# A change to a kernel

A Trainium2 kernel in raw Bass. Each change is traced through the code before it is run; then its result is given, and at the end why.

## The kernel

This version passes the check below. Parts that the changes do not touch are left out, as marked.

~~~python
from contextlib import ExitStack
# ... lines 2 to 7 stand in the diff
ALU = mybir.AluOpType
ACT = mybir.ActivationFunctionType
AX_X = mybir.AxisListType.X
P = 128
B, S, D = 2, 1024, 256
T = B * S
NT = T // P
KD = D // P
CH = 512
NCH = T // CH
TPC = CH // P
TPB = S // P
FU = 512
UNIT = KD * FU * 2 + FU // P * D
# ... lines 22 to 30 left out
def build(nc, a, out):
    ctx = ExitStack()
    with ctx:
        def sb(name, shape, dt=F32, on=ctx):
            return on.enter_context(nc.sbuf_tensor("sb_" + name, shape, dt))
        def sem(name):
            return nc.alloc_semaphore(name=name)
# ... lines 38 to 40 left out
        rows2_in, rows2_out = scratch("rows2_in", SLOT_TILES2 * P), scratch("rows2_out", SLOT_TILES2 * P)
        rows3_in, rows3_out = scratch("rows3_in", E3 * CAP), scratch("rows3_out", E3 * CAP)
        xtok = sb("xtok", [P, NT, D])
        ctok = sb("ctok", [P, NT, D])
# ... lines 45 to 51 stand in the diff
        iota_e = sb("iota_e", [P, E0])
        condT = sb("condT", [P, KD, B])
        psum = ctx.enter_context(nc.psum_tensor("ps", [P, 8, 512], F32))
        def stage_load():
            loaded, cleared, made, zeroed = sem("ld_in"), sem("ld_cleared"), sem("ld_made"), sem("ld_zeroed")
# ... lines 57 to 85 left out
        def stage_to_features(tag, tok, feat):
            turned, used = sem(tag + "_turned"), sem(tag + "_used")
# ... lines 88 to 106 left out
        def stage_to_tokens(tag, feat, tok):
            turned = sem(tag + "_turned")
            with nc.Block() as block:
                @block.tensor
                def _(pe):
                    for b in range(8):
                        for q in range(2):
                            for k in range(KD):
                                t0 = (2 * b + q) * P
# ... lines 116 to 128 left out
        def stage_l0_cond():
            with ExitStack() as own:
                w = sb("l0c_w", [P, KD, D], on=own)
                w2 = sb("l0c_w2", [P, KD, D], on=own)
# ... lines 133 to 136 left out
                loaded, order, squares, norm, root, demod, folded, done = (
                    sem("l0c_" + n) for n in ("loaded", "order", "squares", "norm", "root", "demod", "folded", "done"))
                with nc.Block() as block:
# ... lines 140 to 143 left out
                    def _(dve):
# ... lines 145 to 148 left out
                        dve.tensor_tensor(w2[:], w[:], w[:], ALU.mult).then_inc(squares, 1)
# ... lines 150 to 159 left out
                        for n in range(8):
                            dve.wait_ge(done, n + 1)
                            b, c, o = n // 4, n // 2 % 2, n % 2
                            t0 = b * S + c * CH
                            dve.tensor_scalar(fc[:, o, t0:t0 + CH], psum[:, n, :], d[:, o, b:b + 1], None, ALU.mult)
# ... lines 165 to 169 left out
                    def _(pe):
                        pe.wait_ge(squares, 1)
                        for o in range(KD):
                            for k in range(KD):
                                last = pe.matmul(psum[:, 0, o * B:(o + 1) * B], w2[:, k, o * P:(o + 1) * P],
# ... lines 175 to 178 left out
                        for n in range(8):
                            b, c, o = n // 4, n // 2 % 2, n % 2
                            t0 = b * S + c * CH
                            for k in range(KD):
# ... lines 183 to 228 stand in the diff
                                    pe.wait_ge(added, 2 * (n - 1) + half + 1)
# ... lines 230 to 260 stand in the diff
                                to = acc[:, c * TPC + 2 * half:c * TPC + 2 * half + 2, :].rearrange("p i d -> p (i d)")
                                if u == 0:
                                    ins = dve.tensor_copy(to, psum[:, 4 + half, :])
# ... lines 264 to 277 stand in the diff
                        for r in range(2):
# ... lines 279 to 304 stand in the diff
                            for half in range(2):
                                if not first:
                                    pe.wait_ge(added, 16 * i + 2 * m + half - 1)
# ... lines 308 to 345 stand in the diff
                                    if not (first and m < NCH):
                                        dve.wait_ge(added, 16 * i + 2 * (m - NCH) + half + 1)
                                    for q in range(2):
                                        t = c * TPC + 2 * half + q
                                        ins = dve.scalar_tensor_tensor(
                                            out=acc[:, t, :], in0=psum[:, 4 + half, q * D:(q + 1) * D],
# ... lines 352 to 360 stand in the diff
            for i in range(NT):
                parts = [(feat[:, k, i * P:(i + 1) * P], wr[:, k, :]) for k in range(KD)]
                if extra is not None:
                    parts += [(extra[:, k, i // TPB, :], wr[:, KD + k, :]) for k in range(KD)]
                for n, (x, w) in enumerate(parts):
                    last = pe.matmul(psum[:, 0, i * E:(i + 1) * E], x, w, start=(n == 0), stop=(n == len(parts) - 1))
# ... lines 367 to 384 left out
        def stage_slots(tag, onehots, E, tiles, slots, tile_expert, last_tile):
            K = len(onehots)
            N = K * T
            with ExitStack() as own:
# ... lines 389 to 396 left out
                turned, copied, iotas, counted, started, ended, cols, order, experts = (
                    sem(f"{tag}_{n}") for n in ("turned", "copied", "iotas", "counted", "started", "ended", "cols",
                                                "order", "experts"))
                G = N // CH
                with nc.Block() as block:
# ... lines 402 to 427 left out
                    def _(act):
                        for g in range(G):
                            act.wait_ge(turned, g + 1)
                            act.copy(ohT[:, g * CH:(g + 1) * CH], psum[0:E, g % 4, :]).then_inc(copied, 1)
# ... lines 432 to 454 left out
        def stage_scatter(tag, rows, table, slots, K, bound=None):
            sent = sem(tag + "_sent")
# ... lines 457 to 465 left out
        def stage_gather(tag, table, slots, bufs, bound=None):
            got = sem(tag + "_got")
# ... lines 468 to 479 left out
        def stage_sorted_glu(tag, tiles, halves, weights, tile_expert, last_tile, rows_in, rows_out):
            NE = weights.shape[0]
            ring = 4 // halves
            F = halves * FU
            NF = F // P
            W = halves * UNIT
            with ExitStack() as own:
                r_in = sb(tag + "_rin", [P, 2, D], on=own)
                rT = sb(tag + "_rT", [P, 2, KD, P], on=own)
                sg = sb(tag + "_sg", [P, halves, FU], on=own)
                h = sb(tag + "_h", [P, halves, FU], on=own)
                hT = sb(tag + "_hT", [P, halves, FU], on=own)
                r_out = sb(tag + "_rout", [P, 2, D], on=own)
# ... lines 493 to 499 stand in the diff
                src = rows_in.rearrange("(j p) d -> j p d", p=P)
                dst = rows_out.rearrange("(j p) d -> j p d", p=P)
                with nc.Block() as block:
                    @block.sync
                    def _(sp):
                        def load(e, r, place, first):
                            if not first:
                                sp.wait_ge(down, sp.value_load(last_tile[0:1, bass.ds(e - ring, 1)], min_val=1,
                                                               max_val=tiles + 1))
                            sp.dma_start(wring[:, place, :], weights[bass.ds(e, 1)].rearrange("e p n -> p (e n)")
                                         ).then_inc(w_in[r], 16)
                        for place in range(ring):
# ... lines 512 to 514 left out
                        with sp.Fori(1, NE // ring) as i:
                            for place in range(ring):
                                e = ring * i + place
# ... lines 518 to 533 left out
                    def wgate(place, k, v):
                        return wring[:, place, k * F + v * FU:k * F + (v + 1) * FU].rearrange("p s n -> p (s n)")
                    def wup(place, k, v):
                        return wring[:, place, (KD + k) * F + v * FU:(KD + k) * F + (v + 1) * FU].rearrange("p s n -> p (s n)")
                    def wdown(place, f):
                        return wring[:, place, 2 * KD * F + f * D:2 * KD * F + (f + 1) * D].rearrange("p s n -> p (s n)")
                    @block.tensor
                    def _(pe):
# ... lines 542 to 548 left out
                        def turn_hidden(j):
                            for v in range(halves):
                                pe.wait_ge(hidden, j * halves + v + 1)
# ... lines 552 to 556 left out
                        def down_product(j, first=False):
# ... lines 558 to 564 left out
                            last.then_inc(down, 1)
                        def tile(i, r, first=False, second=False, last_tile=False):
# ... lines 567 to 583 left out
                            for v in range(halves):
                                if not first:
                                    pe.wait_ge(hidden, (j - 1) * halves + v + 1)
# ... lines 587 to 648 left out
                    def _(dve):
                        def multiply(j, first):
                            for v in range(halves):
                                dve.wait_ge(up, j * halves + v + 1)
                                dve.wait_ge(silu, j * halves + v + 1)
                                if not first:
                                    dve.wait_ge(hid_t, (j - 1) * halves + v + 1)
                                dve.tensor_tensor(h[:, v, :], sg[:, v, :], psum[:, 2 + v, :], ALU.mult).then_inc(hidden, 1)
# ... lines 657 to 669 left out
        def stage_l0_route(own, rows):
            E = E0
            wr = sb("r0_w", [P, KD, E], on=own)
            L = sb("r0_L", [P, NT, E], on=own)
# ... lines 674 to 735 left out
        def stage_l1_project(w5, U, hm, differ):
            q = acc[:].rearrange("p i d -> p (i d)").rearrange("p (o t) -> p o t", o=KD)
            WQ, WK, WT = 0, 1, 3
            with ExitStack() as own:
# ... lines 740 to 745 left out
                part = sb("l1_part", [P, KD, B, 2], on=own)
# ... lines 747 to 846 left out
        def stage_l1_attend(U):
            with ExitStack() as own:
# ... lines 849 to 861 left out
                half = S // 2
# ... lines 863 to 978 left out
        def stage_l1_gating(rw, shared=None):
# ... lines 980 to 984 left out
            with ExitStack() as own:
# ... lines 986 to 991 left out
                L, tmp, oh1, oh2, gated = (sb(tag + "" + m, [P, n, E], on=own) for m in ("L", "tmp", "oh1", "oh2", "gated"))
                top, small = (sb(tag + "" + m, [P, n], on=own) for m in ("top", "small"))
                loaded, sq, done, order, roots, rooted, shifted, expd = (
                    sem(tag + m) for m in ("loaded", "sq", "done", "order", "roots", "rooted", "shifted", "expd"))
                with nc.Block() as block:
# ... lines 997 to 1028 left out
                    def _(dve):
# ... lines 1030 to 1047 left out
                        link(dve.tensor_tensor(L[:], L[:], gb[:].unsqueeze(1).to_broadcast([P, n, E]), ALU.subtract))
                        pick(dve, link, L[:], top[:], oh1[:], tmp[:], small[:], E, n)
                        link(dve.scalar_tensor_tensor(out=gated[:], in0=oh1[:], scalar=-1e30, in1=L[:],
                                                      op0=ALU.mult, op1=ALU.add))
                        pick(dve, link, gated[:], small[:], oh2[:], tmp[:], top[:], E, n)
                        link(dve.tensor_tensor(oh1[:], oh1[:], oh2[:], ALU.add))
                        link(dve.tensor_scalar(gated[:], L[:], 0.0, None, ALU.max))
                        link(dve.tensor_scalar(L[:], gated[:], 0.0, None, ALU.is_gt))
# ... lines 1056 to 1059 left out
                        link(dve.tensor_reduce(top[:], gated[:], AX_X, ALU.max))
                        dve.tensor_tensor(tmp[:], gated[:], over_e(top[:], E), ALU.subtract).then_inc(shifted, 1)
                        dve.wait_ge(expd, 1)
                        link(dve.tensor_tensor(tmp[:], tmp[:], L[:], ALU.mult))
# ... lines 1064 to 1070 stand in the diff
            with nc.Block() as block:
                @block.sync
                def _(sp):
                    sp.dma_start(w, a["l1_qkv"]).then_inc(loaded, 16)
                @block.tensor
                def _(pe):
                    def expert(e, first):
                        for i in range(NT):
                            if not (first and i < 4):
                                pe.wait_ge(added, NT * e + i - 3)
                            for k in range(KD):
                                last = pe.matmul(psum[:, i % 4, 0:C3], fc[:, k, i * P:(i + 1) * P],
                                                 w[:, bass.ds(e, 1), k, :].rearrange("p e c -> p (e c)"),
                                                 start=(k == 0), stop=(k == KD - 1))
                            last.then_inc(done, 1)
                    pe.wait_ge(loaded, 16)
                    expert(0, True)
                    with pe.Fori(1, E1) as e:
                        expert(e, False)
                @block.vector
                def _(dve):
                    dve.memset(qkv[:], 0.0).then_inc(cleared, 1)
                    dve.wait_ge(cleared, 1)
                    def expert(e, first):
                        for i in range(NT):
                            dve.wait_ge(done, NT * e + i + 1)
                            if not first:
                                dve.wait_ge(added, NT * (e - 1) + i + 1)
                            dve.scalar_tensor_tensor(out=qkv[:, i, :], in0=psum[:, i % 4, 0:C3],
                                                     scalar=rw[:, i, bass.ds(e, 1)], in1=qkv[:, i, :],
                                                     op0=ALU.mult, op1=ALU.add).then_inc(added, 1)
                    expert(0, True)
                    with dve.Fori(1, E1) as e:
                        expert(e, False)
        def stage_l1_causal(qkv, aoT, rinv):
            qk = acc[:].rearrange("p i d -> p (i d)").rearrange("p (o t) -> p o t", o=2)
            scale = float(H1) ** -0.5
            with ExitStack() as own:
# ... lines 1109 to 1114 left out
                cleared, cmd, td, tc, sd, scaled, sc2, maxd, negd, expd, ptd, ptc, pvd, pvc = (
                    sem("c1_" + n) for n in ("cleared", "cmd", "td", "tc", "sd", "scaled", "sc2", "maxd", "negd", "expd",
                                             "ptd", "ptc", "pvd", "pvc"))
                with nc.Block() as block:
# ... lines 1119 to 1164 left out
                    def _(act):
                        for n in range(8):
                            act.wait_ge(td, n + 1)
                            act.copy(qk[:, n // NCH, n % NCH * CH:(n % NCH + 1) * CH], psum[:, n % 2, :]).then_inc(tc, 1)
                        for n in range(NT):
# ... lines 1170 to 1174 left out
                            act.copy(aoT[:, n * P:(n + 1) * P], psum[:, 4 + n % 2, 0:P]).then_inc(pvc, 1)
                    @block.vector
                    def _(dve):
# ... lines 1178 to 1194 left out
                        for n in range(NT):
# ... lines 1196 to 1199 left out
                            if n >= 2:
                                dve.wait_ge(pvd, n - 1)
                            dve.tensor_copy(pT[:, n % 2, 0:w], psum[:, 2:4, :].rearrange("p c t -> p (c t)")[:, 0:w]
# ... lines 1203 to 1209 stand in the diff
                @block.sync
                def _(sp):
                    sp.dma_start(w, a["l1_o"]).then_inc(loaded, 16)
                @block.tensor
                def _(pe):
                    def expert(e, first):
                        for i in range(NT):
                            if not (first and i < 4):
                                pe.wait_ge(added, NT * e + i - 3)
                            pe.matmul(psum[:, i % 4, 0:D], aoT[:, i * P:(i + 1) * P],
                                      w[:, bass.ds(e, 1), :].rearrange("p e c -> p (e c)"),
                                      start=True, stop=True).then_inc(done, 1)
                    pe.wait_ge(loaded, 16)
                    expert(0, True)
                    with pe.Fori(1, E1) as e:
                        expert(e, False)
                @block.vector
                def _(dve):
                    dve.tensor_tensor(rw[:], rw[:], over_e(rinv[:], E1), ALU.mult).then_inc(ready, 1)
                    dve.wait_ge(ready, 1)
                    def expert(e, first):
                        for i in range(NT):
                            dve.wait_ge(done, NT * e + i + 1)
                            if not first:
                                dve.wait_ge(added, NT * (e - 1) + i + 1)
                            dve.scalar_tensor_tensor(out=xtok[:, i, :], in0=psum[:, i % 4, 0:D],
                                                     scalar=rw[:, i, bass.ds(e, 1)], in1=xtok[:, i, :],
                                                     op0=ALU.mult, op1=ALU.add).then_inc(added, 1)
                    expert(0, True)
                    with dve.Fori(1, E1) as e:
# ... lines 1240 to 1246 stand in the diff
            c = sb("f1_c", [P, KD, B], on=outer)
            rw = sb("f1_rw", [P, B, E1], on=outer)
            wloaded = sem("f1_wloaded")
            with ExitStack() as own:
# ... lines 1251 to 1261 left out
                loaded, lims, sd, maxd, expd, pd, pc, zd, zc, ztd, ztc, ohd, od, cd, order = (
                    sem("f1_" + n) for n in ("loaded", "lims", "sd", "maxd", "expd", "pd", "pc", "zd", "zc", "ztd", "ztc",
# ... lines 1264 to 1354 left out
            with ExitStack() as own:
# ... lines 1356 to 1360 left out
                vd, avd, outd, spread, turned, order = (
                    sem("f1_" + n) for n in ("vd", "avd", "outd", "spread", "turned", "order2"))
                with nc.Block() as block:
# ... lines 1364 to 1383 left out
                    def _(dve):
# ... lines 1385 to 1399 left out
                        for b in range(B):
                            dve.wait_ge(turned, b + 1)
                            half = xtok[:, b * TPB:(b + 1) * TPB, :]
                            dve.tensor_tensor(half, half, psum[:, 2 + b, 0:D].unsqueeze(1).to_broadcast([P, TPB, D]),
                                              ALU.add)
        def with_own_semaphores(part, *given):
# ... lines 1406 to 1410 left out
        def layer1():
            with ExitStack() as own:
# ... lines 1413 to 1419 left out
                def all_rows_masked_alike():
                    with ExitStack() as outer:
                        stage_l1_same_rows(outer, w5, U, hm)
                def any_mask():
                    stage_rows_times("v1", fx, w5[:, 2, :, :], ctok)
                    stage_l1_attend(U)
                    stage_to_features("o1", acc, fc)
# ... lines 1427 to 1440 stand in the diff
                with nc.If(count == 0):
                    with_own_semaphores(all_rows_masked_alike)
                with nc.Else():
                    with_own_semaphores(any_mask)
                nc.end_all_ifs()
        def stage_sigmoid_top2(tag, router, bias, gates):
            E = E2
            with ExitStack() as own:
# ... lines 1449 to 1453 left out
                loaded, spread, done, sig, order = (sem(f"{tag}_{n}") for n in ("loaded", "spread", "done", "sig", "order"))
# ... lines 1455 to 1490 left out
        def stage_softmax_route(tag, own, E, router, picks):
# ... lines 1492 to 1496 left out
            loaded, done, shifted, expd, order = (sem(f"{tag}_{n}") for n in ("loaded", "done", "shifted", "expd", "order"))
            with nc.Block() as block:
# ... lines 1499 to 1510 left out
                def _(dve):
# ... lines 1512 to 1515 left out
                    dve.tensor_tensor(pr[:], tmp[:], over_e(small[:], E), ALU.subtract).then_inc(shifted, 1)
# ... lines 1517 to 1604 left out
        def stage_capacity_experts():
            NF = 4
            W = KD * FU + NF * D
            R2 = CAP - P
            with ExitStack() as own:
# ... lines 1610 to 1620 left out
                rows_t, rows_c, up, hidden, down, outc = (
# ... lines 1622 to 1821 left out
~~~

## The check

Each version is built for the chip and then run in the instruction-level simulator with its race detector on. The run must end, and the outputs must be finite and agree with the reference within bounds. A version can fail by a data race, a semaphore race, a deadlock, NaN or inf, wrong values, a read of memory that it has not written, or a refusal by the build. The simulator fills memory that was never written with NaN and refuses most reads of bytes that still belong to an earlier tile. The race detector takes semaphore waits and drains, with what follows from them, as order. Queue order serves between TensorE's matmuls and transposes, except in the row-tile case below; on another engine it does not order a compute instruction's write after an earlier compute instruction's read, whatever the distance. It also counts as data races, when nothing orders them, two engines on one PSUM bank and 32-partition quadrant, reads included; two matmuls from different row tiles of one tiling mode into one bank and quadrant; and two Pool instructions in which different Q7 cores both read or both write the same 16 partitions, the cores being counted from each operand's start partition. A wait on an engine's compute instruction covers its earlier compute instructions. Most reads of SBUF or PSUM bytes last written under another tensor's name are refused, padding included.

## Change 1, to the kernel above

~~~diff
--- before.py
+++ after.py
@@ -2,6 +2,7 @@
 import concourse.bass as bass
 from concourse import mybir
 F32 = mybir.dt.float32
+F32R = mybir.dt.float32r
 I32 = mybir.dt.int32
 U32 = mybir.dt.uint32
 U8 = mybir.dt.uint8
@@ -45,7 +46,6 @@
         acc = sb("acc", [P, NT, D])
         fx = sb("fx", [P, KD, T])
         fc = sb("fc", [P, KD, T])
-        wbuf = sb("wbuf", [P, 2, 2 * UNIT])
         ident = sb("ident", [P, P])
         tri = sb("tri", [P, P])
         ones = sb("ones", [P, P])
@@ -183,46 +183,58 @@
                                 last = pe.matmul(psum[:, n, :], wb[:, b, k, o * P:(o + 1) * P],
                                                  fx[:, k, t0:t0 + CH], start=(k == 0), stop=(k == KD - 1))
                             last.then_inc(done, 1)
+        def matmul_split(pe, to, w, x, start, stop):
+            pe.matmul(to, w[0], x[0], start=start, stop=False)
+            pe.matmul(to, w[0], x[1], start=False, stop=False)
+            return pe.matmul(to, w[1], x[0], start=False, stop=stop)
         def stage_glu(tag, feat, units):
             NU = units.shape[0]
             N = NU * NCH
             NF = FU // P
             with ExitStack() as own:
                 sg = sb(tag + "_sg", [P, 2, CH], on=own)
-                h = sb(tag + "_h", [P, 2, NF, CH], on=own)
+                product = sb(tag + "_product", [P, 2, CH], on=own)
+                wbuf = sb(tag + "_wbuf", [P, NU, UNIT], on=own)
+                ws = sb(tag + "_ws", [P, 2, UNIT], F32R, on=own)
+                fs = sb(tag + "_fs", [P, 2, 2, KD, CH], F32R, on=own)
+                hs = sb(tag + "_hs", [P, 2, 2, NF, CH], F32R, on=own)
                 loaded = [sem(f"{tag}_w{u}") for u in range(NU)]
-                both, gated, hidden, down, added = (sem(f"{tag}_{n}") for n in ("both", "gated", "hidden", "down", "added"))
+                whigh, wsplit, fhigh, fsplit, both, gated, multiplied, high, hidden, down, added = (
+                    sem(f"{tag}_{n}") for n in ("whigh", "wsplit", "fhigh", "fsplit", "both", "gated", "multiplied",
+                                                "high", "hidden", "down", "added"))
                 with nc.Block() as block:
                     @block.sync
                     def _(sp):
                         for u in range(NU):
                             sp.dma_start(wbuf[:, u, 0:UNIT], units[u]).then_inc(loaded[u], 16)
-                    def wgate(u, k, f):
-                        return wbuf[:, u, k * FU + f * P:k * FU + (f + 1) * P]
-                    def wup(u, k, f):
-                        return wbuf[:, u, (KD + k) * FU + f * P:(KD + k) * FU + (f + 1) * P]
-                    def wdown(u, f):
-                        return wbuf[:, u, 2 * KD * FU + f * D:2 * KD * FU + (f + 1) * D]
+                    UP_END = 2 * KD * FU
+                    parts = [(0, UP_END), (UP_END, UNIT)]
+                    def wgate(k, f):
+                        return [ws[:, part, k * FU + f * P:k * FU + (f + 1) * P] for part in range(2)]
+                    def wup(k, f):
+                        return [ws[:, part, (KD + k) * FU + f * P:(KD + k) * FU + (f + 1) * P] for part in range(2)]
+                    def wdown(f):
+                        return [ws[:, part, UP_END + f * D:UP_END + (f + 1) * D] for part in range(2)]
                     @block.tensor
                     def _(pe):
                         def gate_up(n):
                             u, c = n // NCH, n % NCH
                             if c == 0:
-                                pe.wait_ge(loaded[u], 16)
+                                pe.wait_ge(wsplit, 2 * u + 1)
+                            pe.wait_ge(fsplit, n + 1)
                             for f in range(NF):
                                 m = n * NF + f
                                 if m >= 2:
-                                    pe.wait_ge(hidden, m - 1)
+                                    pe.wait_ge(multiplied, m - 1)
                                 for j, w in enumerate((wgate, wup)):
                                     for k in range(KD):
-                                        last = pe.matmul(psum[:, m % 2 * 2 + j, :], w(u, k, f),
-                                                         feat[:, k, c * CH:(c + 1) * CH],
-                                                         start=(k == 0), stop=(k == KD - 1))
+                                        last = matmul_split(pe, psum[:, m % 2 * 2 + j, :], w(k, f),
+                                                            [fs[:, n % 2, part, k, :] for part in range(2)],
+                                                            k == 0, k == KD - 1)
                                 last.then_inc(both, 1)
-                        gate_up(0)
-                        for n in range(N):
-                            if n + 1 < N:
-                                gate_up(n + 1)
+                        def down_all(n):
+                            if n % NCH == 0:
+                                pe.wait_ge(wsplit, 2 * (n // NCH) + 2)
                             pe.wait_ge(hidden, NF * (n + 1))
                             for half in range(2):
                                 if n >= 1:
@@ -230,31 +242,76 @@
                                 for q in range(2):
                                     for f in range(NF):
                                         t0 = (2 * half + q) * P
-                                        last = pe.matmul(psum[:, 4 + half, q * D:(q + 1) * D],
-                                                         h[:, n % 2, f, t0:t0 + P], wdown(n // NCH, f),
-                                                         start=(f == 0), stop=(f == NF - 1))
+                                        last = matmul_split(pe, psum[:, 4 + half, q * D:(q + 1) * D],
+                                                            [hs[:, n % 2, part, f, t0:t0 + P] for part in range(2)],
+                                                            wdown(f), f == 0, f == NF - 1)
                                 last.then_inc(down, 1)
+                        gate_up(0)
+                        for n in range(N):
+                            if n + 1 < N and (n + 1) % NCH:
+                                gate_up(n + 1)
+                            down_all(n)
+                            if n + 1 < N and (n + 1) % NCH == 0:
+                                gate_up(n + 1)
                     @block.scalar
                     def _(act):
+                        def weights_high(u):
+                            act.wait_ge(loaded[u], 16)
+                            if u:
+                                act.wait_ge(down, 2 * NCH * u)
+                            for lo, hi in parts:
+                                act.copy(ws[:, 0, lo:hi], wbuf[:, u, lo:hi]).then_inc(whigh, 1)
+                        def features_high(n):
+                            if n >= 2:
+                                act.wait_ge(both, NF * (n - 1))
+                            c = n % NCH
+                            act.copy(fs[:, n % 2, 0, :, :], feat[:, :, c * CH:(c + 1) * CH]).then_inc(fhigh, 1)
+                        def hidden_high(m):
+                            n, f = m // NF, m % NF
+                            if n >= 2 and f == 0:
+                                act.wait_ge(down, 2 * (n - 1))
+                            act.wait_ge(multiplied, m + 1)
+                            act.copy(hs[:, n % 2, 0, f, :], product[:, m % 2, :]).then_inc(high, 1)
+                        features_high(0)
+                        weights_high(0)
                         for m in range(N * NF):
+                            n, f = m // NF, m % NF
+                            if f == 0 and n and n % NCH == 0:
+                                hidden_high(m - 1)
+                                weights_high(n // NCH)
+                            if f == 0 and n + 1 < N:
+                                features_high(n + 1)
                             act.wait_ge(both, m + 1)
                             if m >= 2:
-                                act.wait_ge(hidden, m - 1)
+                                act.wait_ge(multiplied, m - 1)
                             act.activation(sg[:, m % 2, :], psum[:, m % 2 * 2, :], ACT.Silu).then_inc(gated, 1)
+                            if m and not (f == 0 and n % NCH == 0):
+                                hidden_high(m - 1)
+                        hidden_high(N * NF - 1)
                     @block.vector
                     def _(dve):
-                        def multiply(n):
-                            if n >= 2:
-                                dve.wait_ge(down, 2 * (n - 1))
-                            for f in range(NF):
-                                m = n * NF + f
-                                dve.wait_ge(gated, m + 1)
-                                dve.tensor_tensor(h[:, n % 2, f, :], sg[:, m % 2, :], psum[:, m % 2 * 2 + 1, :],
-                                                  ALU.mult).then_inc(hidden, 1)
-                        multiply(0)
-                        for n in range(N):
-                            if n + 1 < N:
-                                multiply(n + 1)
+                        def weights_low(u):
+                            for q, (lo, hi) in enumerate(parts):
+                                dve.wait_ge(whigh, 2 * u + q + 1)
+                                dve.tensor_tensor(ws[:, 1, lo:hi], wbuf[:, u, lo:hi], ws[:, 0, lo:hi],
+                                                  ALU.subtract).then_inc(wsplit, 1)
+                        def features_low(n):
+                            dve.wait_ge(fhigh, n + 1)
+                            c = n % NCH
+                            dve.tensor_tensor(fs[:, n % 2, 1, :, :], feat[:, :, c * CH:(c + 1) * CH],
+                                              fs[:, n % 2, 0, :, :], ALU.subtract).then_inc(fsplit, 1)
+                        def multiply(m):
+                            dve.wait_ge(gated, m + 1)
+                            if m >= 2:
+                                dve.wait_ge(hidden, m - 1)
+                            dve.tensor_tensor(product[:, m % 2, :], sg[:, m % 2, :], psum[:, m % 2 * 2 + 1, :],
+                                              ALU.mult).then_inc(multiplied, 1)
+                        def hidden_low(m):
+                            dve.wait_ge(high, m + 1)
+                            parity, f = m // NF % 2, m % NF
+                            dve.tensor_tensor(hs[:, parity, 1, f, :], product[:, m % 2, :], hs[:, parity, 0, f, :],
+                                              ALU.subtract).then_inc(hidden, 1)
+                        def add(n):
                             u, c = n // NCH, n % NCH
                             for half in range(2):
                                 dve.wait_ge(down, 2 * n + half + 1)
@@ -264,14 +321,38 @@
                                 else:
                                     ins = dve.tensor_tensor(to, psum[:, 4 + half, :], to, ALU.add)
                                 ins.then_inc(added, 1)
+                        features_low(0)
+                        weights_low(0)
+                        for m in range(N * NF):
+                            n, f = m // NF, m % NF
+                            new_unit = f == 0 and n and n % NCH == 0
+                            if new_unit:
+                                hidden_low(m - 1)
+                                add(n - 1)
+                                weights_low(n // NCH)
+                            if f == 0 and n + 1 < N:
+                                features_low(n + 1)
+                            multiply(m)
+                            if m and not new_unit:
+                                hidden_low(m - 1)
+                            if f == NF - 1 and n % NCH:
+                                add(n - 1)
+                        hidden_low(N * NF - 1)
+                        add(N - 1)
         def stage_gelu_experts(tag, feat, experts, gates, scale_before, scale_after):
             NF = 2
             W = KD * NF * P + NF * D
             NE = experts.shape[0]
             with ExitStack() as own:
                 h = sb(tag + "_h", [P, 2, NF, CH], on=own)
+                hs = sb(tag + "_hs", [P, 2, 2, NF, CH], F32R, on=own)
+                fs = sb(tag + "_fs", [P, 2, KD, T], F32R, on=own)
+                wbuf = sb(tag + "_wbuf", [P, 2, W], on=own)
+                ws = sb(tag + "_ws", [P, 2, 2, W], F32R, on=own)
                 loaded = [sem(f"{tag}_w{r}") for r in range(2)]
-                up, hidden, down, added, scaled = (sem(f"{tag}_{n}") for n in ("up", "hidden", "down", "added", "scaled"))
+                whigh, wsplit, fhigh, fsplit, up, raw, high, hidden, down, added, scaled = (
+                    sem(f"{tag}_{n}") for n in ("whigh", "wsplit", "fhigh", "fsplit", "up", "raw", "high", "hidden",
+                                                "down", "added", "scaled"))
                 with nc.Block() as block:
                     @block.sync
                     def _(sp):
@@ -279,26 +360,35 @@
                             sp.dma_start(wbuf[:, r, 0:W], experts[r]).then_inc(loaded[r], 16)
                         with sp.Fori(1, NE // 2) as i:
                             for r in range(2):
-                                sp.wait_ge(down, 8 * (2 * i + r - 1))
+                                sp.wait_ge(wsplit, 2 * i + r - 1)
                                 sp.dma_start(wbuf[:, r, 0:W], experts[bass.ds(2 * i + r, 1)].rearrange("e p n -> p (e n)")
                                              ).then_inc(loaded[r], 16)
                     def w1(r, k, f):
-                        return wbuf[:, r, k * NF * P + f * P:k * NF * P + (f + 1) * P]
+                        return [ws[:, r, part, k * NF * P + f * P:k * NF * P + (f + 1) * P] for part in range(2)]
                     def w2(r, f):
-                        return wbuf[:, r, KD * NF * P + f * D:KD * NF * P + (f + 1) * D]
+                        return [ws[:, r, part, KD * NF * P + f * D:KD * NF * P + (f + 1) * D] for part in range(2)]
+                    def pairs(pair, engine):
+                        pair(0, True, False)
+                        with engine.Fori(1, NE // 2 - 1) as i:
+                            pair(i, False, False)
+                        pair(NE // 2 - 1, False, True)
+                    def expert_to_split(m, last):
+                        return {1: (1, 1), 5: None if last else (2, 0)}.get(m)
                     @block.tensor
                     def _(pe):
                         def up_part(i, m, first):
                             r, c = m // NCH, m % NCH
                             if c == 0:
-                                pe.wait_ge(loaded[r], 16 * (i + 1))
+                                pe.wait_ge(wsplit, 2 * i + r + 1)
+                            if first and r == 0:
+                                pe.wait_ge(fsplit, c + 1)
                             for f in range(NF):
-                                if not first:
-                                    pe.wait_ge(hidden, 16 * i + 2 * m + f - 3)
+                                if not (first and m < 2):
+                                    pe.wait_ge(raw, 16 * i + 2 * m + f - 3)
                                 for k in range(KD):
-                                    last = pe.matmul(psum[:, (2 * m + f) % 4, :], w1(r, k, f),
-                                                     feat[:, k, c * CH:(c + 1) * CH],
-                                                     start=(k == 0), stop=(k == KD - 1))
+                                    last = matmul_split(pe, psum[:, (2 * m + f) % 4, :], w1(r, k, f),
+                                                        [fs[:, part, k, c * CH:(c + 1) * CH] for part in range(2)],
+                                                        k == 0, k == KD - 1)
                                 last.then_inc(up, 1)
                         def down_part(i, m, first):
                             pe.wait_ge(hidden, 16 * i + 2 * m + 2)
@@ -308,38 +398,65 @@
                                 for q in range(2):
                                     for f in range(NF):
                                         t0 = (2 * half + q) * P
-                                        last = pe.matmul(psum[:, 4 + half, q * D:(q + 1) * D],
-                                                         h[:, m % 2, f, t0:t0 + P], w2(m // NCH, f),
-                                                         start=(f == 0), stop=(f == NF - 1))
+                                        last = matmul_split(pe, psum[:, 4 + half, q * D:(q + 1) * D],
+                                                            [hs[:, m % 2, part, f, t0:t0 + P] for part in range(2)],
+                                                            w2(m // NCH, f), f == 0, f == NF - 1)
                                 last.then_inc(down, 1)
-                        def pair(i, first):
+                        def pair(i, first, last):
                             up_part(i, 0, first)
                             for m in range(2 * NCH):
                                 if m + 1 < 2 * NCH:
-                                    up_part(i, m + 1, first and m + 1 < 2)
+                                    up_part(i, m + 1, first)
                                 down_part(i, m, first and m == 0)
-                        pair(0, True)
-                        with pe.Fori(1, NE // 2) as i:
-                            pair(i, False)
+                        pairs(pair, pe)
                     @block.scalar
                     def _(act):
-                        def pair(i, first):
+                        def weights_high(i, e, r):
+                            act.wait_ge(loaded[r], 16 * (i + e // 2 + 1))
+                            act.copy(ws[:, r, 0, :], wbuf[:, r, 0:W]).then_inc(whigh, 1)
+                        def pair(i, first, last):
                             for m in range(2 * NCH):
+                                split = expert_to_split(m, last)
+                                if split:
+                                    if not (first and m == 1):
+                                        act.wait_ge(down, 16 * i + 2 * m - 2)
+                                    weights_high(i, *split)
                                 for f in range(NF):
                                     act.wait_ge(up, 16 * i + 2 * m + f + 1)
                                     if not (first and m < 2):
+                                        act.wait_ge(hidden, 16 * i + 2 * m + f - 3)
+                                    act.activation(h[:, m % 2, f, :], psum[:, (2 * m + f) % 4, :],
+                                                   ACT.Gelu).then_inc(raw, 1)
+                                    if not (first and m < 2):
                                         act.wait_ge(down, 16 * i + 2 * m - 2)
-                                    act.activation(h[:, m % 2, f, :], psum[:, (2 * m + f) % 4, :],
-                                                   ACT.Gelu).then_inc(hidden, 1)
-                        pair(0, True)
-                        with act.Fori(1, NE // 2) as i:
-                            pair(i, False)
+                                    act.wait_ge(raw, 16 * i + 2 * m + f + 1)
+                                    act.copy(hs[:, m % 2, 0, f, :], h[:, m % 2, f, :]).then_inc(high, 1)
+                        weights_high(0, 0, 0)
+                        for c in range(NCH):
+                            act.copy(fs[:, 0, :, c * CH:(c + 1) * CH], feat[:, :, c * CH:(c + 1) * CH]).then_inc(fhigh, 1)
+                        pairs(pair, act)
                     @block.vector
                     def _(dve):
+                        def weights_low(i, e, r):
+                            dve.wait_ge(whigh, 2 * i + e + 1)
+                            dve.tensor_tensor(ws[:, r, 1, :], wbuf[:, r, 0:W], ws[:, r, 0, :],
+                                              ALU.subtract).then_inc(wsplit, 1)
+                        weights_low(0, 0, 0)
+                        for c in range(NCH):
+                            dve.wait_ge(fhigh, c + 1)
+                            dve.tensor_tensor(fs[:, 1, :, c * CH:(c + 1) * CH], feat[:, :, c * CH:(c + 1) * CH],
+                                              fs[:, 0, :, c * CH:(c + 1) * CH], ALU.subtract).then_inc(fsplit, 1)
                         dve.tensor_scalar(acc[:], acc[:], scale_before, None, ALU.mult).then_inc(scaled, 1)
                         dve.wait_ge(scaled, 1)
-                        def pair(i, first):
+                        def pair(i, first, last):
                             for m in range(2 * NCH):
+                                split = expert_to_split(m, last)
+                                if split:
+                                    weights_low(i, *split)
+                                for f in range(NF):
+                                    dve.wait_ge(high, 16 * i + 2 * m + f + 1)
+                                    dve.tensor_tensor(hs[:, m % 2, 1, f, :], h[:, m % 2, f, :], hs[:, m % 2, 0, f, :],
+                                                      ALU.subtract).then_inc(hidden, 1)
                                 r, c = m // NCH, m % NCH
                                 for half in range(2):
                                     dve.wait_ge(down, 16 * i + 2 * m + half + 1)
@@ -352,9 +469,7 @@
                                             scalar=gates[:, t, bass.ds(2 * i + r, 1)], in1=acc[:, t, :],
                                             op0=ALU.mult, op1=ALU.add)
                                     ins.then_inc(added, 1)
-                        pair(0, True)
-                        with dve.Fori(1, NE // 2) as i:
-                            pair(i, False)
+                        pairs(pair, dve)
                         dve.wait_ge(added, 8 * NE)
                         dve.tensor_scalar(ctok[:], acc[:], scale_after, None, ALU.mult)
         def logits_on_pe(pe, feat, wr, E, extra=None):
@@ -493,7 +608,7 @@
                 w_in = [sem(f"{tag}_w_in{r}") for r in range(2)]
                 x_in = [sem(f"{tag}_x_in{r}") for r in range(2)]
                 stored = [sem(f"{tag}_stored{r}") for r in range(2)]
-                wring = wbuf[:].rearrange("p r n -> p (r n)").rearrange("p (s n) -> p s n", s=ring)
+                wring = sb(tag + "_wring", [P, ring, W], on=own)
                 rows_t, rows_c, gate, silu, up, hidden, hid_t, hid_c, down, outc = (
                     sem(f"{tag}_{n}") for n in ("rows_t", "rows_c", "gate", "silu", "up", "hidden",
                                                 "hid_t", "hid_c", "down", "outc"))
@@ -1064,7 +1179,7 @@
                         link(dve.tensor_reduce(small[:], tmp[:], AX_X, ALU.add))
                         link(dve.reciprocal(small[:], small[:]))
                         dve.tensor_tensor(rw[:], tmp[:], over_e(small[:], E), ALU.mult)
-        def stage_l1_qkv(rw, qkv):
+        def stage_l1_qkv(wbuf, rw, qkv):
             C3 = 3 * H1
             w = wbuf[:].rearrange("p r n -> p (r n)").rearrange("p (e k c) -> p e k c", e=E1, k=KD)
             loaded, cleared, done, added = (sem("q1_" + n) for n in ("loaded", "cleared", "done", "added"))
@@ -1203,7 +1318,7 @@
                                             ).then_inc(ptc, 1)
                         dve.wait_ge(expd, NT)
                         dve.reciprocal(rinv[:], sums[:])
-        def stage_l1_out(rw, rinv, aoT):
+        def stage_l1_out(wbuf, rw, rinv, aoT):
             w = wbuf[:, 0, 0:E1 * D].rearrange("p (e c) -> p e c", c=D)
             loaded, ready, done, added = (sem("o1_" + n) for n in ("loaded", "ready", "done", "added"))
             with nc.Block() as block:
@@ -1240,7 +1355,7 @@
                         expert(e, False)
         def stage_l1_same_rows(outer, w5, U, hm):
             WV, WO = 2, 4
-            w = wbuf[:].rearrange("p r n -> p (r n)")
+            w = sb("f1_wbuf", [P, 4 * UNIT], on=outer)[:]
             wv = w[:, 0:E1 * KD * H1].rearrange("p (e k c) -> p e k c", e=E1, k=KD)
             wo = w[:, E1 * KD * H1:E1 * (KD * H1 + D)].rearrange("p (e c) -> p e c", c=D)
             cb = sb("f1_cb", [P, KD, B, P], on=outer)
@@ -1427,14 +1542,15 @@
                     stage_rows_times("w1", fc, w5[:, 4, :, :], ctok)
                     stage_to_features("b1", ctok, fc)
                     with ExitStack() as own2:
+                        wbuf = sb("l1_wbuf", [P, 2, 2 * UNIT], on=own2)
                         rw = sb("l1_rw", [P, NT, E1], on=own2)
                         rinv = sb("l1_rinv", [P, NT], on=own2)
                         qkv = sb("l1_qkv", [P, NT, 3 * H1], on=own2)
                         aoT = fx[:, 0, :]
                         stage_l1_gating(rw)
-                        stage_l1_qkv(rw, qkv)
+                        stage_l1_qkv(wbuf, rw, qkv)
                         stage_l1_causal(qkv, aoT, rinv)
-                        stage_l1_out(rw, rinv, aoT)
+                        stage_l1_out(wbuf, rw, rinv, aoT)
                     stage_to_features("a2", xtok, fx)
                 with_own_semaphores(projections)
                 count = nc.values_load(differ[0:1, 0:1], min_val=0, max_val=S * S)
~~~

### Trace

1. The hunks in order.
- `F32R` is added. The global `wbuf` (`[P, 2, 2*UNIT]`) goes.
- `matmul_split` issues three matmuls in place of one.
- `stage_glu`: new `product`, `wbuf`, `ws`, `fs`, `hs`; semaphores `whigh`, `wsplit`, `fhigh`, `fsplit`, `multiplied`, `high`; new orders on PE, ACT and DVE. PSUM banks 0-3 and 4-5 stay.
- `stage_gelu_experts`: split `hs`, `fs`, `ws`, own `wbuf`; loops become `pairs`.
- `stage_sorted_glu`: `wring` is its own tensor. The layer-1 stages take `wbuf` as an argument or allocate `f1_wbuf`.

2. Space. UNIT = 2\*512\*2 + 4\*256 = 3072. The five persistent tensors take 5\*16384 = 81920 bytes per partition, `ident`, `tri`, `ones` 1536, and `iota_e`, `condT` little. The old `wbuf[:, u, 0:UNIT]` had two places, so NU is at most 2. GLU: sg 4096, product 4096, wbuf 24576, ws 24576, fs 16384, hs 32768, together 106496. The total is about 190000 bytes, 185.6 KiB, against about 208 KiB usable, as the Trainium skill's SBUF page gives it. GELU: 8192+16384+32768+8192+16384 = 81920, smaller. `wring` is ring\*W = 4\*UNIT = 48 KiB, the size removed. `l1_wbuf` and `f1_wbuf` are 48 KiB too. Outer tensors live around the GLU call are not printed; about 22 KiB remains for them.

3. Accumulation in `matmul_split`. Only the first product carries `start`, and only when k or f is 0; the other two pass `start=False`. In bank 4+half, q=0 is complete before q=1 starts and clears the bits, and clearing leaves data. The second group uses other columns. Sums are right: high·high, high·low, low·high, with low·low dropped, a tiny term. Both operands are F32R, output fp32 within one bank (512 columns, or 256 at q\*D). The DVE subtractions have both inputs in SBUF at partition 0, so no quadrant mismatch. `product` and `h` are fp32 in SBUF.

4. GLU, PE order with NCH=4, NF=4: G0, G1, D0, G2, D1, G3, D2, D3, G4, G5, D4 and on. Is a gate bank rewritten early? m uses banks m%2\*2 and +1; `pe.wait_ge(multiplied, m - 1)` means multiply(m-2) is done, which waited `gated` m-1, so ACT's read is done as well.

5. GLU, `fs`. features_high(2) runs at m=4 and waits `both` ≥ 4: G0 has finished, and G0 waited `fsplit` ≥ 1, so DVE's read of the high half is finished. features_high(4) at m=12 waits `both` ≥ 12, i.e. G2, the last user of slot 0. features_low waits `fhigh` n+1 and inherits that order. PE reads after `fsplit` n+1.

6. GLU, `product` and `sg`. multiply(m) overwrites product[m%2]; its readers are hidden_high(m-2) and hidden_low(m-2). `dve.wait_ge(hidden, m - 1)` covers the second, which waited `high` m-1 for the first. hidden_low(m-2) was issued in iteration m-1, so the wait can be met. At m=16 the early hidden_low(15) takes `hidden` to 16, and multiply(17) needs 16. `sg` is guarded by `multiplied` m-1 on ACT.

7. GLU, `hs`. hidden_high(8), issued at m=9, waits `down` ≥ 2: D0 is finished, and D0 waited `hidden` ≥ 4, so DVE's reads of slot 0 are covered. For f=1..3 the wait stands earlier in ACT's stream. hidden_low(8) follows `high` ≥ 9, behind that wait. Its own read of `product` is ordered because ACT waited `multiplied` m+1 before `high`.

8. GLU, the unit change. ACT at m=16: hidden_high(15), then `loaded[1]` and `down` ≥ 8. DVE at m=16: hidden_low(15) makes `hidden` 16, add(3) waits `down` 7, 8. PE D3 needs `hidden` 16 and `added` 5 and 6; add(2) ran at m=15. So D3 runs, `down` is 8, ACT copies the weights, DVE splits them, `wsplit` 3 releases G4. `fsplit` 5 came at m=12. Could D3 be stuck behind G4? No: PE leaves G4 until after `down_all(3)`. Overwriting `ws` is safe since D3 follows G0-G3. D4 needs `wsplit` 4.

9. GLU, adds. add(0), add(1), add(2) at m=7, 11, 15, add(3) at 16, none at 19, add(4) at 23, then 27, 31, and add(7) last. D5 needs `added` 9, 10, from m=23; ACT's hidden_high(24), at m=25, needs `down` ≥ 10, i.e. D4. D4 needs `hidden` 20, given at m=20. The cycle does not close. The read of `acc` in unit 1 is ordered through `down`, PE having waited `added` 2(n-1)+half+1.

10. GELU, weights. Experts are split in the order 0, then 1 at m=1, 2 at m=5, so `wsplit` counts experts. The loader waits 2i+r-1: for i=1, r=0 that is 1, expert 0 read by both ACT and DVE. ACT waits loaded[r] ≥ 16(i+e//2+1): e=2 gives 16(i+2), the second load into place 0 when i=0. No two loads share `loaded[r]` in flight. `ws` place 0 is rewritten after `down` ≥ 16i+8, m=3 finished; place 1 at m=1 after `down` ≥ 16i. With `last`, m=5 splits nothing, so no load is missing.

11. GELU, progress at m=5: D3 needs up(4) first, which needs `wsplit` 2i+2 (given at m=1) and `raw` 16i+5, 16i+6 (chunk 2). D3 needs `hidden` 16i+8 and `added` 16i+5, 16i+6. All precede ACT's wait at m=5. Pair i+1's first up part needs `wsplit` 2i+3, split at m=5 of pair i. No circle.

12. GELU, buffers. Bank g%4 with g=2m+f: the wait for `raw` 16i+g-3 is the Gelu of g-4. First pair, m<2 uses banks 0-3 fresh; m=2 waits for 1. `h`: `hidden` 16i+2m+f-3 is the low split of m-2. `hs`: `down` 16i+2m-2 is chunk m-2, for i=1, m=0 the value 14. ACT's copy of its own Gelu waits `raw`. `fs` is written once, `fsplit` c+1 read in the first expert. Final `added` 8\*NE holds. For small NE the middle `Fori` could be empty; E2 is not printed.

13. `wring` as its own tensor: is any part read unwritten? Each place is filled by `load` over all W columns. `l1_wbuf` is filled whole by the `l1_qkv` load before `stage_l1_out` loads its part, same name. The body lines that load `f1_wbuf` are left out; its size is unchanged.

14. Semaphores: GLU gains 6 names per call and GELU 6, against the 256 on the core, of which some are reserved. The whole count is not printed and cannot be formed.

15. Weighing. No fault follows from the printed lines. The riskiest new access is the overwrite of `ws` at the unit change, closed by `act.wait_ge(down, 2 * NCH * u)` with G4 placed after D3. Remaining doubt sits in how the builder takes F32R operands and in the unseen semaphore total. The forecast is a pass.

Verdict before the run: it passes the check (chance of passing: 80 in 100).

### Result

The version passed the check.

## Why change 1 passed

A near version deadlocked:

~~~text
DeadlockException: Deadlock detected!
simulate(): machine quiescent with 31 timeline(s) still parked — deadlock:
  core 0 I-1036: parked on SemWait { wait: SyncWait { sync_type: semaphore, id: 136, ant_name: Some("g0_down"), wait_mode: sem_ge_imm, wait_value: Some(2), wait_reg: None }, receive_overhead_ns: 4 }
  core 0 I-1128: parked on SemWait { wait: SyncWait { sync_type: semaphore, id: 136, ant_name: Some("g0_down"), wait_mode: sem_ge_imm, wait_value: Some(1), wait_reg: None }, receive_overhead_ns: 7 }
[cut]
~~~

From that version to this one (the hunks that bear on the fault; 8 others are left out):

~~~diff
--- before.py
+++ after.py
@@ -196,7 +195,8 @@
                 sg = sb(tag + "_sg", [P, 2, CH], on=own)
                 product = sb(tag + "_product", [P, 2, CH], on=own)
+                wbuf = sb(tag + "_wbuf", [P, NU, UNIT], on=own)
                 ws = sb(tag + "_ws", [P, 2, UNIT], F32R, on=own)
                 fs = sb(tag + "_fs", [P, 2, 2, KD, CH], F32R, on=own)
-                hs = sb(tag + "_hs", [P, 2, NF, CH], F32R, on=own)
+                hs = sb(tag + "_hs", [P, 2, 2, NF, CH], F32R, on=own)
                 loaded = [sem(f"{tag}_w{u}") for u in range(NU)]
                 whigh, wsplit, fhigh, fsplit, both, gated, multiplied, high, hidden, down, added = (
@@ -244,5 +244,5 @@
                                         t0 = (2 * half + q) * P
                                         last = matmul_split(pe, psum[:, 4 + half, q * D:(q + 1) * D],
-                                                            [hs[:, part, f, t0:t0 + P] for part in range(2)],
+                                                            [hs[:, n % 2, part, f, t0:t0 + P] for part in range(2)],
                                                             wdown(f), f == 0, f == NF - 1)
                                 last.then_inc(down, 1)
@@ -269,8 +269,8 @@
                         def hidden_high(m):
                             n, f = m // NF, m % NF
-                            if n and f == 0:
-                                act.wait_ge(down, 2 * n)
+                            if n >= 2 and f == 0:
+                                act.wait_ge(down, 2 * (n - 1))
                             act.wait_ge(multiplied, m + 1)
-                            act.copy(hs[:, 0, f, :], product[:, m % 2, :]).then_inc(high, 1)
+                            act.copy(hs[:, n % 2, 0, f, :], product[:, m % 2, :]).then_inc(high, 1)
                         features_high(0)
                         weights_high(0)
@@ -309,5 +309,6 @@
                         def hidden_low(m):
                             dve.wait_ge(high, m + 1)
-                            dve.tensor_tensor(hs[:, 1, m % NF, :], product[:, m % 2, :], hs[:, 0, m % NF, :],
+                            parity, f = m // NF % 2, m % NF
+                            dve.tensor_tensor(hs[:, parity, 1, f, :], product[:, m % 2, :], hs[:, parity, 0, f, :],
                                               ALU.subtract).then_inc(hidden, 1)
                         def add(n):
@@ -335,5 +336,5 @@
                             if m and not new_unit:
                                 hidden_low(m - 1)
-                            if f == 0 and n and n % NCH:
+                            if f == NF - 1 and n % NCH:
                                 add(n - 1)
                         hidden_low(N * NF - 1)
~~~

The easiest place to break is the GLU's add on VectorE. Apart from the last chunk of a unit, PE issues `gate_up(n + 1)` before `down_all(n)`, so D0 stands behind G1. The last f of G1 is m=7 and waits for `multiplied` 6, which is `multiply(5)`.

The near version called `add(n - 1)` at `f == 0`. At m=4 VectorE ran `multiply(4)` and `hidden_low(3)`, then waited for `down` 1 with `multiplied` at 5. G1 could not end, so D0 never ran. That is likely I-1128.

I-1036, waiting for `down` 2, is likely `hidden_high(4)` on ScalarE with the old `act.wait_ge(down, 2 * n)`. By the code that wait alone would not close the circle: `gated` 6 precedes it, and `multiply(5)` needs only `hidden` 4 (not run).

Now `if f == NF - 1 and n % NCH:` puts add(0) at m=7, behind `multiply(7)`, so G1 and then D0 can finish. The second `hs` slot relaxes ScalarE's wait: `hidden_high(4)` waits for nothing on `down`, and `hidden_high(8)` only for D0. At the unit change add(3) comes before `multiply(16)`, which is safe because G4 is issued after D3. The rule comes from the code: each engine works through its own stream in order, and these semaphore waits cross.

On a chip. No chip run of this version is shown, and a pass in the simulator leaves that open.

The trace in hindsight. The forecast was right, with the decisive circle only partly closed. Steps 8 and 9 come nearest: step 8 runs the unit change fully, and step 9 places the adds at m=7, 11, 15, 16, 23. But step 9 supports "The cycle does not close" with `hidden` 20 for D4 and leaves out that D4 also stands behind G5. G5's last f, m=23, needs `multiplied` 22, given by `multiply(21)`, before add(4) at m=23. The same test for add(0) against G1 is missing, and that is where the near version stopped. The result settles the doubts about F32R operands, the semaphore total and the SBUF room beside unprinted tensors, as far as build and simulator go. Steps 2, 12, 13 and 14 name left-out lines.

To carry over. When a software pipeline issues the next chunk's first product ahead of this chunk's last one, check for each wait on the last product that the waiting engine has already issued everything the next chunk's first product needs.
